# Graph neighbour aggregation layer followed by a gated feed-forward block

A Trainium2 kernel in raw Bass, and a series of changes to it. Each change is traced through the code, then its result is given.

The kernel handles 49 blocks of up to 128 nodes (`BLOCKS`) with one hand-scheduled program per engine. A first phase normalises x, multiplies it by the neighbour weights and stores the result in `table`; the main phase then walks `SLOTS` slots of `TICKS` ticks, in which rows are gathered by edge, summed into PSUM, combined with the node's own product, normalised and passed through up and down products listed in `FSTEPS`. The sync engine issues the loads, stores and fp16 transposes, the Pool engine gathers rows, the tensor engine multiplies, and the scalar and vector engines scale, normalise and split results into high and low halves. Buffers such as `xgroup`, `hsx`, `x1T`, `ystage` and `xj` are rings whose reuse is ordered by counting semaphores. The look-ahead of the statistics loop and the order of SP's DMAs decide how many transfers are in flight at once.

## The inputs

The reference program's inputs, by name, type and shape:

~~~text
x: float32 [6250, 512]
src: int32 [106250]
dst: int32 [106250]
L0_gnn_W_self: float32 [512, 512]
L0_gnn_b_self: float32 [512]
L0_gnn_W_neigh: float32 [512, 512]
L0_gnn_gamma: float32 [512]
L0_gnn_beta: float32 [512]
L0_gnn_alpha: float32 []
L0_ffn_w_gate: float32 [1408, 512]
L0_ffn_w_up: float32 [1408, 512]
L0_ffn_w_down: float32 [512, 1408]
~~~

## The kernel

This version passes the check below. Parts that the changes do not touch are left out, as marked.

~~~python
from contextlib import ExitStack
import numpy as np
import concourse.bass as bass
from concourse import mybir
ALU = mybir.AluOpType
ACT = mybir.ActivationFunctionType
F32 = mybir.dt.float32
F16 = mybir.dt.float16
I32 = mybir.dt.int32
AX = mybir.AxisListType
RMAX = bass.bass_isa.ReduceOp.max
P = 128
EPS = 1e-5
XSCALE = 1024.0
RSQRT_GUESS = float(0x5F1FFFF9 - (1 << 31))
RSQRT_FIRST, RSQRT_GAIN = 2.38924456, 0.703952253
EXPONENT_BITS = 0x7F800000
TWICE_BIAS_BITS = float(0x7F000000)
STEPS = 18
PER_LOAD = 3
LOADS = STEPS // PER_LOAD
TICKS = 18
BIG = float(1 << 17)
FAR = 20000.0
def after(eng, s, n):
    if n > 0:
        eng.wait_ge(s, n)
def build(nc, x, src, dst, W_self, b_self, W_neigh, gamma, beta, alpha, w_gate, w_up, w_down, out):
    N, D = x.shape
    E = src.shape[0]
    FFN = w_gate.shape[0]
    KT = D // P
    FT = FFN // P
    NG = FT * KT
    BLOCKS = -(-N // P)
    LAST = N - (BLOCKS - 1) * P
    PASS = STEPS * P
    EP = 125
    SEG = 17
    EROW = E // EP
    NSEG = EROW // SEG
    assert EP * NSEG * SEG == E
    GROUP = 7
    GROUPS = BLOCKS // GROUP
    assert GROUP * GROUPS == BLOCKS
    SIZE = [1] + [4] * 12
    FIRST = [sum(SIZE[:c]) for c in range(len(SIZE))]
    CHUNKS = len(SIZE)
    assert sum(SIZE) == BLOCKS
    WIDTH = [min(N - f * P, n * P) for f, n in zip(FIRST, SIZE)]
    CHUNK_OF = [c for c in range(CHUNKS) for _ in range(SIZE[c])]
    HELD_X, HELD_Y = 8, KT
    HELD = HELD_X + HELD_Y + FT
    HELD_BLOCKS = [7, 10, 12, 15, 18, 20, 23, 26, 28, 31, 34, 36] + list(range(BLOCKS - FT, BLOCKS))
    assert len(HELD_BLOCKS) == HELD
    NTH_HELD = {b: d for d, b in enumerate(HELD_BLOCKS)}
    LATER = [b for b in range(BLOCKS) if b not in NTH_HELD]
    NTH_LATER = {b: n for n, b in enumerate(LATER)}
    LATER_AT = [3, 6, 9, 12]
    HELD_IN = [6, 5, 4, 4, 4]
    HELD_FIRST = 5
    assert sum(HELD_IN) == HELD and HELD_BLOCKS[0] >= len(HELD_IN) + 2
    HELD_AT = {}
    d = 0
    for t, count in enumerate(HELD_IN):
        quarters = [(d + q // KT, q % KT) for q in range(count * KT)]
        ahead = HELD_FIRST * KT if t == 0 else 0
        HELD_AT[t, -1] = quarters[:ahead]
        rest = quarters[ahead:]
        if t == 1:
            HELD_AT[t, 0], rest = rest[:KT], rest[KT:]
        for n, quarter in enumerate(rest):
            HELD_AT.setdefault((t, 2 + n * 16 // len(rest)), []).append(quarter)
        d += count
    LANES = 6
    FROM_LANES = 5
    GROUPS_OF = {"up": KT, "down": FT, "own": KT, "out": 1}
    XJR, X1R = 2, 12
    sums_left = [(c, kind, i, w) for c in range(CHUNKS)
                 for kind, n in (("up", FT), ("down", 2)) for i in range(n) for w in range(2)]
    own_left = [b for b in LATER if b >= FROM_LANES]
    FSTEPS, BEFORE, in_bank, turn = [], {}, [None] * LANES, 0
    AT = {}
    PACE, EVEN = 38.0, 35.0
    READY_TICKS = {BLOCKS // 5: 20.8, CHUNKS - 1: 16.2}
    pos, own_free, outs_left = 5.12, [0] * (FROM_LANES + XJR - 1) + [5.6], []
    while sums_left or outs_left or any(in_bank):
        turn += 1
        for bank_of in range(LANES):
            if turn < bank_of:
                continue
            held_sums, g = in_bank[bank_of] or (None, 0)
# ... lines 93 to 107 left out
                    continue
                if held_sums:
                    BEFORE[job] = held_sums
                held_sums, g = job, 0
            c, kind, i, w = held_sums
            if c and (kind, i, g, w) == ("up", 0, 0, 0):
                pos = max(pos, FIRST[c] + SIZE[c] + 1 + READY_TICKS.get(c, 19.2) / TICKS, 7.1)
            t, k = int(pos), int((pos - int(pos)) * TICKS)
            AT.setdefault((t, k), []).append(len(FSTEPS))
            FSTEPS.append((c, kind, i, g, w, bank_of))
            in_bank[bank_of] = (held_sums, g + 1)
            if (kind, g) == ("own", KT - 1):
                own_free[NTH_LATER[i] + XJR] = pos + 0.25
            pos += (2 if kind == "own" else 1 if kind == "out" else 0.58 if c == 0 else SIZE[c] / 4) / (PACE if t < BLOCKS - FT else EVEN)
    assert not own_left
    SID = {key[:5]: s for s, key in enumerate(FSTEPS)}
    NSTEPS = len(FSTEPS)
    TAKES = {}
    for s, (c, kind, i, g, w, bank_of) in enumerate(FSTEPS):
        if kind == "down":
            TAKES.setdefault((c, g), s)
    for t in range(2, BLOCKS + 2):
        c = CHUNK_OF[t - 2]
        ups_of = [[at for at, steps in AT.items() for s in steps if FSTEPS[s][0] == n and FSTEPS[s][1] == "up"] for n in (c - 2, c)]
        assert c < 2 or max(ups_of[0]) < (t, 12), (t, max(ups_of[0]))
        assert min(ups_of[1]) >= ((t + 1, 1) if t < BLOCKS + 1 else (t, 16)), (t, min(ups_of[1]))
    SLOT_OF = {s: t for (t, k), steps in AT.items() for s in steps}
    def norm_tick(t):
        return 7 if t < BLOCKS + 1 else 4
    AGG_AT = [[] for _ in range(TICKS)]
    for j in range(STEPS):
        AGG_AT[2 + j * (TICKS - 2) // STEPS].append(j)
    def is_last(kind, g):
        return kind == "own" or g == GROUPS_OF[kind] - 1
    BY_VECTOR, NTH = {}, {}
    counts, products = [0, 0], 0
# ... lines 144 to 149 left out
    HIGH_AT = {SID[c, "up", f, KT - 1, 1] + 3: (c, f) for c in range(CHUNKS) for f in range(FT)}
    ends = [SID[c, "up", f, KT - 1, 1] for c in range(CHUNKS) for f in range(FT)]
    LOW_AT = {a + min(6, b - a - 1): divmod(u, FT) for u, (a, b) in enumerate(zip(ends, ends[2:] + [NSTEPS + 6] * 2))}
    DN_NTH = {key: n + 1 for n, key in enumerate(sorted(
# ... lines 154 to 157 left out
    LAST_DOWN = [max(SID[c, "down", i, FT - 1, w] for i in range(2) for w in range(2)) for c in range(CHUNKS)]
    assert len(HIGH_AT) == len(LOW_AT) == CHUNKS * FT and max(LOW_AT) < NSTEPS
    assert all(b - a > 3 for a, b in zip(ends, ends[2:]))
    AT_OF = {s: at for at, steps in AT.items() for s in steps}
# ... lines 162 to 167 left out
    TURN_AT, ADD_TICK = {}, {}
# ... lines 169 to 177 left out
    OUT_SID = {i: s for s, (c, kind, i, g, w, bank_of) in enumerate(FSTEPS) if kind == "out"}
    assert list(OUT_SID) == list(range(FIRST[-1], BLOCKS))
    ADD_AT = {}
# ... lines 181 to 183 left out
    SLOTS = max(AT)[0] + 1
    def last_use_of_x1T(c):
        return max(SID[c, "up", i, KT - 1, w] for i in range(FT) for w in range(2)) + 1
    def last_use_of_hT(c, f):
        return max(SID[c, "down", i, f, w] for i in range(2) for w in range(2)) + 1
    RANGES_FROM = 9
    LOAD_AHEAD = 19
    TILE_AT, TURN_TILE_AT = {}, {}
# ... lines 192 to 199 left out
    TILE_BLOCK = {n: at for at, tiles in TILE_AT.items() for n in tiles}
    PIECES = [(0, 0, 16), (0, 16, 28), (0, 28, NG)] + [(1, lo, min(lo + 8, NG)) for lo in range(0, NG, 8)] + [
        (2, FT * i, FT * i + FT) for i in range(KT)]
    PIECE_AT = {}
# ... lines 204 to 208 left out
    table = nc.dram_tensor("node_table", (BLOCKS * P, 2 * D), F16, kind="Internal").ap()
    own_rows = nc.dram_tensor("own_rows", ((BLOCKS + 1) * P, D), F32, kind="Internal").ap()
    BIAS = BLOCKS * P
    xnt_rows = nc.dram_tensor("xnt_rows", (BLOCKS * P, D), F32, kind="Internal").ap()
    src_pad = nc.dram_tensor("src_pad", (E + PASS,), I32, kind="Internal").ap()
    dst_pad = nc.dram_tensor("dst_pad", (E + PASS,), F32, kind="Internal").ap()
    with ExitStack() as ctx:
        def sb(name, shape, dt):
            return ctx.enter_context(nc.sbuf_tensor(name, shape, dt))
        def bank(name):
            return ctx.enter_context(nc.psum_tensor(name, [P, 512], F32))
        def sem(name):
            return ctx.enter_context(nc.semaphore(name))
# ... lines 222 to 229 left out
        HSR = 3
# ... lines 231 to 282 left out
        XLAST = rows32[:, 2 * GROUP]
# ... lines 284 to 291 left out
        hsxflat = hsx[:, :, :].rearrange("p a b -> p (a b)").bitcast(F16)
        wcmp = hsxflat[:, 0:4 * D].rearrange("p (n s g k) -> p n s g k", n=2, s=2, g=KT)
        absolutes = hsxflat[:, 7 * D:8 * D].rearrange("p (g k) -> p g k", g=KT)
        WTR = 3
        wtern = hsxflat[:, 4 * D:7 * D].rearrange("p (n g k) -> p n g k", n=WTR, g=KT)
        work16 = work[:, :, :].rearrange("p a b -> p (a b)").bitcast(F16).rearrange("p (a b) -> p a b", b=2 * D)
        YR = 6
        ystage = [work16[:, i] for i in range(3)] + [hsxflat[:, i * D:(i + 2) * D] for i in (8, 10)] + [x1[:, X1R - 1].bitcast(F16)]
        XTR = 6
        xnT_ring = [tile.rearrange("p (k n) -> p k n", k=KT) for i in range(3) for tile in (work[:, 3 + i], rows32[:, 15 + i])]
        held = [x1Tflat.bitcast(F32)[:, i * D:(i + 1) * D].rearrange("p (k n) -> p k n", k=KT) for i in range(HELD_X)]
        held += [yT[:, i, :].rearrange("p (k n) -> p k n", k=KT) for i in range(HELD_Y)]
        held += [hflat.bitcast(F32)[:, i * D:(i + 1) * D].rearrange("p (k n) -> p k n", k=KT) for i in range(FT)]
        def xb(i):
            return XLAST if i == BLOCKS - 1 else xgroup[(i // GROUP) % 3][:, i % GROUP]
        def xnT(i):
            return held[NTH_HELD[i]] if i in NTH_HELD else xnT_ring[NTH_LATER[i] % XTR]
# ... lines 309 to 313 left out
        YB = LANES
# ... lines 315 to 318 left out
        def nth_out(b):
            return (b % 2, b // 2) if b < BLOCKS - 2 else (2 + b % 2, 0)
        HSDR = 4
        hsd = [acc[:, i // 2, i % 2] for i in range(HSDR)]
        LOADED = [(0, 1), (1, 2), (2, 4), (4, 7)] + [(GROUP * g, GROUP * g + GROUP) for g in range(1, GROUPS)]
        STAT = LOADED
        ld_x = [sem(f"ld_x{g}") for g in range(6)]
        ROWS_R = 14
        ld_row = [sem(f"ld_row{i}") for i in range(ROWS_R)]
        ld_xlast, ld_dst, ld_pads, ld_const, ld_neigh, ld_self = (
            sem(n) for n in ("ld_xlast", "ld_dst", "ld_pads", "ld_const", "ld_neigh", "ld_self"))
        ld_w = [sem(f"ld_w{q}") for q in range(len(PIECES))]
        st_y = [sem(f"st_y{i}") for i in range(YR)]
        st_xt = [sem(f"st_xt{i}") for i in range(XTR)]
        st_bias = sem("st_bias")
        pool_c, pool_w, pool_rng, pool_max, pool_tern = (
# ... lines 335 to 362 left out
        def out_bank(b):
            return f_ps[FSTEPS[OUT_SID[b]][5]] if b in OUT_SID else side_ps
        EARLY = len(HELD_IN)
        def sums(b):
            return f_ps[0] if b < EARLY and b % 2 else agg_ps
        def held_bank(d):
            return f_ps[(2 + d) % 4] if d < HELD_FIRST else f_ps[2 + d % 2]
        def halves(b):
            return hsx[:, (b + 1) % HSR, 0:D].bitcast(F16).rearrange("p (a d) -> p a d", a=2)
        def turned_used(eng, b):
            if b < FROM_LANES:
                eng.wait_ge(p_own, NTH_LATER[b] + 1)
            else:
                eng.wait_ge(p_ff, SID[CHUNK_OF[b], "own", b, KT - 1, 0] + 1)
        def ups(c, f):
            return c * FT + f
        block_ctx = ctx.enter_context(nc.Block())
        @block_ctx.sync
        def _(sp):
            def load_x(g):
                lo, hi = LOADED[g]
                buf = xgroup[(lo // GROUP) % 3][:, lo % GROUP:lo % GROUP + hi - lo]
                sp.dma_start(buf, x[lo * P:hi * P, :].rearrange("(t p) d -> p t d", p=P)).then_inc(ld_x[g], 16)
            def load_block(b):
                sp.wait_ge(a_xn, b - 3 * GROUP + 1)
                if b >= 3 * GROUP + ROWS_R:
                    sp.wait_ge(v_stat, (b - ROWS_R) // GROUP + 4)
                sp.dma_start(xb(b), x[b * P:(b + 1) * P, :]).then_inc(ld_row[(b - 3 * GROUP) % ROWS_R], 16)
            by_tile = [w.rearrange("(i p) (g k) -> p i g k", p=P, k=P) for w in (w_gate, w_up, w_down)]
            def load_piece(q):
                w, lo, hi = PIECES[q]
                if w:
                    sp.wait_ge(v_cmp, (w - 1) * FT + (hi - 1) // KT + 1)
                groups = KT if w < 2 else FT
                sp.dma_start(wstage[:, lo:hi].rearrange("p (i g) k -> p i g k", g=groups),
                             by_tile[w][:, lo // groups:hi // groups]).then_inc(ld_w[q], 16)
# ... lines 399 to 405 left out
            def load_edges(b):
                if b >= 2:
                    sp.wait_ge(gathered[LOADS - 1], (b - 1) * 16 * PER_LOAD)
                    sp.wait_ge(v_dl, b - 1)
                at = sp.value_load(rangei[0:1, b:b + 1], min_val=0, max_val=E)
                sp.dma_start(idx[:, b % 2, :], src_pad[bass.ds(at, PASS)].rearrange("(p e) -> p e", p=P)).then_inc(
                    ld_idx[b % 2], 16)
                sp.dma_start(dstv[:, b % 2, :], dst_pad[bass.ds(at, PASS)].rearrange("(p e) -> p e", p=P)).then_inc(
                    ld_dv[b % 2], 16)
# ... lines 415 to 443 left out
            def store_table(i):
                sp.wait_ge(a_yhi, i + 1)
                sp.wait_ge(v_ylo, i + 1)
                sp.dma_start(table[i * P:(i + 1) * P, :], ystage[i % YR]).then_inc(st_y[i % YR], 16)
            def turn_weights(n):
                w, i = divmod(n, FT)
                sp.wait_ge(pool_tern, n + 1)
                if n == FT:
                    sp.wait_ge(v_rng, 1)
                sp.dma_start_transpose(tern[:, w, i * KT:(i + 1) * KT, :], wtern[:, n % WTR].rearrange("p g k -> p (g k)")).then_inc(
                    ld_tern[n % WTR], 16)
            def store_turned(i):
                n = NTH_LATER[i]
                sp.wait_ge(a_xnT, i + 1)
                sp.dma_start(xnt_rows[i * P:(i + 1) * P, :], xnT(i).rearrange("p k n -> p (k n)")).then_inc(st_xt[n % XTR], 16)
# ... lines 459 to 474 left out
            for i in range(XTR):
                sp.wait_ge(st_xt[i], 16 * len(range(i, len(LATER), XTR)))
            sp.wait_ge(st_bias, 16)
            for i in range(WTR):
                sp.wait_ge(ld_tern[i], 16 * len(range(i, 3 * FT, WTR)))
            def overflow():
                passes, blocks_ = sp.alloc_register("sp_passes"), sp.alloc_register("sp_blocks")
# ... lines 482 to 506 left out
                            sp.sem_inc(sp_turn, 1)
                            sp.reg_add(blocks_, blocks_, 1)
            overflow()
            def begun(b):
                at = sp.value_load(rangei[0:1, 3 * BLOCKS + 1 + b:3 * BLOCKS + 2 + b], min_val=0, max_val=BIAS)
                return own_rows[bass.ds(at, P), :]
            def turn_x1(b):
                c = CHUNK_OF[b]
                n = (b - FIRST[c]) * P
                if c >= 2:
                    sp.wait_ge(p_ff, last_use_of_x1T(c - 2))
                elif b == 0:
                    sp.wait_ge(p_sd, HELD_X)
                sp.wait_ge(a_hi1, b + 1)
                sp.wait_ge(v_lo1, b + 1)
                sp.dma_start_transpose(x1T[:, c % 2].rearrange("p a k n -> p (a k) n")[:, :, n:n + P],
                                       halves(b).rearrange("p a d -> p (a d)")).then_inc(ld_x1T, 16)
            def load_own(b):
                if b >= HSR:
                    sp.wait_ge(v_x1, b - HSR + 1)
                if b >= 4:
                    sp.wait_ge(ld_x1T, 16 * (b - 3))
                n = LAST if b == BLOCKS - 1 else P
                sp.dma_start(hsx[:, b % HSR, 0:D], own_rows[b * P:(b + 1) * P, :] if b in NTH_HELD else begun(b)).then_inc(
                    ld_own[b % HSR], 16)
                sp.dma_start(hsx[0:n, b % HSR, D:], x[b * P:b * P + n, :]).then_inc(ld_own[b % HSR], 16)
            def load_turned(b):
                n = NTH_LATER[b]
                if n >= XJR:
                    turned_used(sp, LATER[n - XJR])
                sp.dma_start(xj[:, n % XJR].rearrange("p k n -> p (k n)"), xnt_rows[b * P:(b + 1) * P, :]).then_inc(
                    ld_xj[n % XJR], 16)
            def load_held(d):
                after(sp, st_hsd[d % HSDR], 16 * (d // HSDR))
                sp.dma_start(hsd[d % HSDR], begun(HELD_BLOCKS[d])).then_inc(ld_hsd[d % HSDR], 16)
            def store_held(d):
                sp.wait_ge(v_hsd, d + 1)
                b = HELD_BLOCKS[d]
                sp.dma_start(own_rows[b * P:(b + 1) * P, :], hsd[d % HSDR]).then_inc(st_hsd[d % HSDR], 16)
            def next_held(d):
                store_held(d)
                if d >= 1 and d + HSDR - 1 < HELD:
                    load_held(d + HSDR - 1)
            def store_out(b):
                sp.wait_ge(v_out, b + 1)
                n = LAST if b == BLOCKS - 1 else P
                sp.dma_start(out[b * P:b * P + n, :], outb[nth_out(b)[0]][0:n]).then_inc(st_out[nth_out(b)[0]], 16)
# ... lines 554 to 560 left out
            for t in range(SLOTS):
# ... lines 562 to 564 left out
                if t == len(HELD_IN):
                    for i in range(HSDR):
                        sp.wait_ge(st_hsd[i], 16 * len(range(i, HELD, HSDR)))
                for k in range(TICKS):
                    for d, quarter in HELD_AT.get((t, k), ()):
# ... lines 570 to 573 left out
                    for s in AT.get((t, k), ()):
                        c, kind, i, g, w, bank_of = FSTEPS[s]
                        if (kind, g) == ("own", KT - 1) and NTH_LATER[i] + XJR < len(LATER):
                            load_turned(LATER[NTH_LATER[i] + XJR])
                        for b in ADD_AT.get(s, ()):
                            store_out(b)
                    if k == norm_tick(t) + 4 and 0 <= t - 2 < BLOCKS:
                        turn_x1(t - 2)
                    if k == 12 and t + 2 < BLOCKS:
                        load_edges(t + 2)
                    if k == 16 and t + 2 < BLOCKS:
                        load_own(t + 2)
                    if (t, k) in ADD_TICK:
                        store_out(ADD_TICK[t, k])
# ... lines 588 to 591 left out
        def _(pool):
# ... lines 593 to 611 left out
            def tern_tile(n):
                pool.wait_ge(v_cmp, n + 1)
                if n >= WTR:
                    pool.wait_ge(ld_tern[n % WTR], 16 * (n // WTR))
                pool.tensor_tensor(wtern[:, n % WTR], wcmp[:, n % 2, 0], wcmp[:, n % 2, 1], ALU.subtract).then_inc(pool_tern, 1)
# ... lines 617 to 628 left out
            for i in range(YR):
                pool.wait_ge(st_y[i], 16 * len(range(i, BLOCKS, YR)))
            for i in range(XTR):
                pool.wait_ge(st_xt[i], 16 * len(range(i, len(LATER), XTR)))
            def gather_load(of, load, s):
                for j in range(load * PER_LOAD, (load + 1) * PER_LOAD):
                    pool.indirect_dma_start(
                        out=rows[:, j, :], out_offset=None, in_=table[:, :],
                        in_offset=bass.IndirectOffsetOnAxis(ap=of[:, j:j + 1], axis=0)).then_inc(s, 16)
# ... lines 638 to 664 left out
        def _(pe):
            pe.sem_inc(o_used, 1)
            pe.wait_ge(pool_c, 4)
            def turn0(i):
                pe.wait_ge(a_xn, i + 1)
                after(pe, a_xnT, i - 1)
                for k in range(KT):
                    mm = pe.transpose(t_ps[i % 2][:, k * P:(k + 1) * P], xn[i % 3][:, k * P:(k + 1) * P], identf[:, :])
                mm.then_inc(p_t0, 1)
            def product(to, turned_rows, weight, k):
                return pe.matmul(to[:, :], turned_rows[:, k, :], weight[:, k, :], start=(k == 0), stop=(k == KT - 1),
                                 skip_group_check=True)
# ... lines 677 to 726 left out
            def weights_turned():
                for i in range(WTR):
                    pe.wait_ge(ld_tern[i], 16 * len(range(i, 3 * FT, WTR)))
            pe.wait_ge(v_rngi, 1)
            overflow()
            def degree(b):
                pe.wait_ge(v_degs, 3 * (b + 1))
                after(pe, v_inv, b)
                after(pe, v_out, turned_back[0])
                pe.matmul(side_ps[:, 0:1], degs[:, :], ones[:, 0:1], start=True, stop=True).then_inc(p_deg, 1)
            def sum_step(b, j):
                agg = sums(b)
                if j == 0:
                    pe.wait_ge(v_hot, b + 1)
                    after(pe, v_h0, b - 1 if b < EARLY else b)
                    if b == 1:
                        pe.wait_ge(v_hsd, HELD_FIRST)
                if j % PER_LOAD == 0:
                    pe.wait_ge(gathered[j // PER_LOAD], (b + 1) * 16 * PER_LOAD)
# ... lines 746 to 751 left out
            def held_part(d, k):
# ... lines 753 to 759 left out
                if k == KT - 1:
                    mm.then_inc(p_sd, 1)
            def own_part(b, k):
                n = NTH_LATER[b]
                if k == 0:
                    after(pe, v_own, n)
                    pe.wait_ge(ld_xj[n % XJR], 16 * (n // XJR + 1))
                mm = product(own_ps, xj[:, n % XJR], wself, k)
                if k == KT - 1:
                    mm.then_inc(p_own, 1)
            turned_back = [0]
            def turn_out(b, degrees):
# ... lines 772 to 781 left out
                for k in range(KT):
                    mm = pe.transpose(out_bank(b)[:, k * P:(k + 1) * P], yT[:, k, t * P:(t + 1) * P], identf[:, :])
                mm.then_inc(p_t4 if c < CHUNKS - 1 else p_ff, 1)
            def step(s):
                if s == 0:
                    weights_turned()
                c, kind, i, g, w, bank_of = FSTEPS[s]
                width = WIDTH[c]
                to = f_ps[bank_of][:, 0:width]
                up = kind == "up"
                if kind == "own" and g:
                    product(f_ps[bank_of], xj[:, NTH_LATER[i] % XJR], wself, g).then_inc(p_ff, 1)
                    return
                if g:
                    before = SID[c, kind, i, g - 1, w]
                    if BY_VECTOR[before]:
                        pe.wait_ge(v_scaled, NTH[before])
                    else:
                        pe.wait_ge(a_scaled, NTH[before])
                elif (c, kind, i, w) not in BEFORE:
                    pe.wait_ge(v_hsd, HELD if bank_of in (2, 3) else HELD_FIRST)
                    if bank_of == 0:
                        pe.wait_ge(v_h0, EARLY - EARLY % 2)
                    if bank_of == LANES - 1:
                        pe.wait_ge(v_own, FROM_LANES)
                else:
                    pc, pkind, pi, pw = BEFORE[c, kind, i, w]
                    if pkind == "own":
                        pe.wait_ge(v_own, NTH_LATER[pi] + 1)
                    elif pkind == "out":
                        pe.wait_ge(v_out, pi + 1)
                    elif pkind == "down":
                        if kind != "out":
                            pe.wait_ge(a_dn, DN_NTH[pc, pi, pw])
                    elif pw == 0:
                        pe.wait_ge(a_silu, ups(pc, pi) + 1)
                    else:
                        pe.wait_ge(v_h, ups(pc, pi) + 1)
                if kind == "out":
                    turn_out(i, BLOCKS)
                    return
                if kind == "own":
                    pe.wait_ge(ld_xj[NTH_LATER[i] % XJR], 16 * (NTH_LATER[i] // XJR + 1))
                    product(f_ps[bank_of], xj[:, NTH_LATER[i] % XJR], wself, g).then_inc(p_ff, 1)
                    return
                if up:
                    if g == 0 and w == 0 and i == 0:
                        last = FIRST[c] + SIZE[c]
                        pe.wait_ge(ld_x1T, 16 * last)
                    lhs = tern[:, w, i * KT + g, :]
                    parts = [x1T[:, c % 2, part, g, 0:width] for part in range(2)]
                else:
                    if s == TAKES[c, g]:
                        pe.wait_ge(v_hlo, ups(c, g) + 1)
                    lhs = tern[:, 2, (2 * i + w) * FT + g, :]
                    parts = [hT[:, part, g, 0:width] for part in range(2)]
                pe.matmul(to, lhs, parts[0], start=g == 0, stop=False, skip_group_check=True)
                pe.matmul(to, lhs, parts[1], start=False, stop=True, skip_group_check=True).then_inc(p_ff, 1)
            pe.wait_ge(v_scl, 1)
            pe.wait_ge(ld_self, 16 * KT)
# ... lines 842 to 861 left out
        def _(act):
            def stat_group(i):
                return next(g for g, (lo, hi) in enumerate(STAT) if i < hi)
            def normalised(i):
                act.wait_ge(v_stat, stat_group(i) + 1)
                after(act, p_t0, i - 2)
                act.activation(xn[i % 3], xb(i), ACT.Identity, bias=nmr[:, i:i + 1], scale=rstd[:, i:i + 1]).then_inc(a_xn, 1)
            def turned(i):
                act.wait_ge(p_t0, i + 1)
# ... lines 871 to 875 left out
                elif NTH_HELD[i] >= HELD_X + HELD_Y:
                    act.wait_ge(v_cmp, 2 * FT + NTH_HELD[i] - HELD_X - HELD_Y + 1)
                act.activation(xnT(i).rearrange("p k n -> p (k n)"), t_ps[i % 2][:, :], ACT.Copy).then_inc(a_xnT, 1)
            def y_high(i):
                act.wait_ge(p_y, i + 1)
                after(act, st_y[i % YR], 16 * (i // YR))
                if i == 0:
                    act.wait_ge(v_osc, 1)
                act.activation(ystage[i % YR][:, 0:D], y_ps[i % YB][:, :], ACT.Copy, scale=osc[:, 0:1]).then_inc(a_yhi, 1)
            def add_absolutes(n):
                w, i = divmod(n, FT)
# ... lines 887 to 909 left out
            def step(s):
                c, kind, i, g, w, bank_of = FSTEPS[s]
                width = WIDTH[c]
                ps = f_ps[bank_of][:, 0:width]
                up = kind == "up"
                j = i * KT + g if up else (2 * i + w) * FT + g
                if not is_last(kind, g):
                    if not BY_VECTOR[s]:
                        act.wait_ge(p_ff, s + 1)
                        act.activation(ps, ps, ACT.Copy, scale=ratio[:, w if up else 2, j:j + 1]).then_inc(a_scaled, 1)
                elif up and w == 0:
                    u = ups(c, i)
                    act.wait_ge(p_ff, s + 1)
                    after(act, v_h, u - 1)
                    if u == 0:
                        for n in range(HSDR):
                            act.wait_ge(st_hsd[n], 16 * len(range(n, HELD, HSDR)))
                    act.activation(acc[:, 0, u % 2, 0:width], ps, ACT.Silu, scale=scl[:, 0, j:j + 1]).then_inc(a_silu, 1)
                elif kind == "down" and not (c == CHUNKS - 1 and w):
                    act.wait_ge(p_ff, s + 1)
                    after(act, p_t4, FIRST[c])
                    act.activation(yT[:, 2 * i + w, 0:width], ps, ACT.Copy, scale=scl[:, 2, j:j + 1]).then_inc(a_dn, 1)
                if s in HIGH_AT:
                    hc, f = HIGH_AT[s]
                    u, width = ups(hc, f), WIDTH[hc]
                    act.wait_ge(v_h, u + 1)
                    if hc:
                        act.wait_ge(p_ff, last_use_of_hT(hc - 1, f))
                    else:
                        act.wait_ge(p_sd, HELD)
                    act.activation(hT[:, 0, f, 0:width], acc[:, 1, u % 2, 0:width], ACT.Copy).then_inc(a_hi, 1)
            def residual(b):
                act.wait_ge(ld_own[b % HSR], 32 * (b // HSR + 1))
                act.activation(hsx[:, b % HSR, D:], hsx[:, b % HSR, D:], ACT.Identity, bias=nmr[:, b:b + 1],
                               scale=rstd1[:, b:b + 1]).then_inc(a_xx, 1)
            def slope(b):
                act.wait_ge(v_t2, b + 1)
                after(act, v_xx, b)
                act.activation(neg, t2, ACT.Relu, scale=-1.0).then_inc(a_neg, 1)
            def norm_x1(b):
                act.wait_ge(v_n1, b + 1)
                after(act, v_lo1, b)
                act.activation(x1s, x1[:, b % X1R], ACT.Identity, bias=nmn[:, 0:1], scale=rsn[:, 1:2]).then_inc(a_x1s, 1)
            def high_x1(b):
                act.wait_ge(a_x1s, b + 1)
                act.wait_ge(v_h0, min(b + 2, BLOCKS))
                act.activation(halves(b)[:, 0], x1s, ACT.Copy, scale=XSCALE).then_inc(a_hi1, 1)
            for t in range(SLOTS):
                for k in range(TICKS):
                    for s in AT.get((t, k), ()):
                        step(s)
                    if k == 4 and t < BLOCKS:
                        residual(t)
                    if k == norm_tick(t) and 0 <= t - 2 < BLOCKS:
                        norm_x1(t - 2)
                    if k == 9 and 0 <= t - 1 < BLOCKS:
                        slope(t - 1)
                    if k == norm_tick(t) + 1 and 0 <= t - 2 < BLOCKS:
                        high_x1(t - 2)
        @block_ctx.vector
        def _(dve):
            dve.sem_inc(o_sum, 1)
            linked = [0]
            def link(ins):
                ins.then_inc(v_pro, 1)
                linked[0] += 1
                dve.wait_ge(v_pro, linked[0])
            def block_stats(b):
                src_ = xb(b)
                link(dve.bn_stats(st6p[:, :], src_))
                link(dve.bn_aggr(mv[:, b, :], st6p[:, :]))
            def group_scales(lo, hi):
# ... lines 982 to 994 left out
                dve.scalar_tensor_tensor(out=nmr[:, lo:hi], in0=mv[:, lo:hi, 0], scalar=-1.0, in1=y, op0=ALU.mult,
                                         op1=ALU.mult).then_inc(v_stat, 1)
            def largest_weight():
                dve.wait_ge(ld_neigh, 16)
                dve.tensor_reduce(wmax[:, 0:1], wneigh.rearrange("p k d -> p (k d)"), AX.X, ALU.max,
                                  apply_absolute_value=True).then_inc(v_wmax, 1)
            def table_scale():
                dve.wait_ge(pool_w, 1)
                link(dve.tensor_scalar(fsc[:, 0, :], wmaxa[:, :], 1e-30, None, ALU.max))
                link(dve.reciprocal(fsc[:, 1, :], fsc[:, 0, :]))
                link(dve.tensor_scalar(fsc[:, 2, :].bitcast(I32), fsc[:, 1, :].bitcast(I32), EXPONENT_BITS, None, ALU.bitwise_and))
                link(dve.tensor_scalar(osc[:, :], fsc[:, 2, :], 2.0 ** 6, None, ALU.mult))
                dve.sem_inc(v_osc, 1)
            def y_low(i):
                dve.wait_ge(a_yhi, i + 1)
                dve.scalar_tensor_tensor(out=ystage[i % YR][:, D:2 * D], in0=y_ps[i % YB][:, :], scalar=osc[:, 0:1],
                                         in1=ystage[i % YR][:, 0:D], op0=ALU.mult, op1=ALU.subtract).then_inc(v_ylo, 1)
            def over_blocks(v):
                return v[0:EP, None, :].broadcast_to((EP, BLOCKS, NSEG))
            def over_segs(v):
                return v[0:EP, :, None].broadcast_to((EP, BLOCKS, NSEG))
            def edge_ranges(i):
# ... lines 1017 to 1040 left out
                if i == RANGES_FROM + 7:
                    dve.tensor_reduce(ranges[0:EP, BLOCKS:2 * BLOCKS], hit[1], AX.X, ALU.max).then_inc(v_rng, 1)
                if i == RANGES_FROM + 15:
                    dve.wait_ge(pool_rng, 1)
# ... lines 1045 to 1070 left out
            def largest_scales():
                dve.tensor_reduce(fmax[:, 0:1], scl[:, 0, :], AX.X, ALU.max)
                dve.tensor_reduce(fmax[:, 1:2], scl[:, 1, :], AX.X, ALU.max).then_inc(v_fmax, 1)
            def hidden_scale():
                dve.wait_ge(pool_max, 1)
# ... lines 1076 to 1094 left out
            def count_edges(b):
                dve.wait_ge(v_hot, b + 1)
                after(dve, p_deg, b)
                for lo, hi in ((0, 44), (44, 88), (88, P)):
                    with nc.allow_low_precision(reason="whole numbers up to STEPS"):
                        dve.tensor_reduce(degs[:, lo:hi], hot[:, b % 2, lo:hi, :], AX.X, ALU.add).then_inc(v_degs, 1)
                    yield
            for b in range(2):
                dve.wait_ge(ld_x[b], 16)
                block_stats(b)
                group_scales(b, b + 1)
            dve.wait_ge(ld_x[2], 16)
            block_stats(2)
            block_stats(3)
            group_scales(2, 4)
            largest_weight()
            dve.wait_ge(ld_x[3], 16)
            for b in range(4, GROUP):
                block_stats(b)
            group_scales(4, GROUP)
            table_scale()
            done = GROUP
            for i in range(BLOCKS):
                upto = min(i + 14, GROUP + 2 * (i + 1), BLOCKS)
                for b in range(done, upto):
                    if b == BLOCKS - 1:
                        dve.wait_ge(ld_xlast, 16)
                    elif b >= 3 * GROUP:
                        dve.wait_ge(ld_row[(b - 3 * GROUP) % ROWS_R], 16 * ((b - 3 * GROUP) // ROWS_R + 1))
                    elif b % GROUP == 0:
                        dve.wait_ge(ld_x[b // GROUP + 3], 16)
                    block_stats(b)
                    if b % GROUP == GROUP - 1:
                        group_scales(b - GROUP + 1, b + 1)
                done = upto
                for n in TILE_AT.get(i, ()):
# ... lines 1131 to 1148 left out
            def overflow():
# ... lines 1150 to 1153 left out
                with dve.If(any_ > 0):
                    with dve.Fori(0, BLOCKS) as b:
                        beyond = dve.value_load(rangei[0:1, bass.ds(b + 2 * BLOCKS, 1)], min_val=0, max_val=E)
                        with dve.If(beyond > 0):
# ... lines 1158 to 1168 left out
                            dve.wait_ge(o_agg, m + 1)
                            dve.tensor_scalar(inv[:, 0:1], own_ps[:, 0:1], 1.0, osc[:, 0:1], ALU.max, ALU.mult).then_inc(o_inv, 1)
                            dve.wait_ge(o_inv, m * 2 + 1)
                            dve.reciprocal(inv[:, 1:2], inv[:, 0:1]).then_inc(o_inv, 1)
# ... lines 1173 to 1178 left out
            def chain(ins):
                ins.then_inc(v_chain, 1)
                chained[0] += 1
            def chain_done():
                after(dve, v_chain, chained[0])
            def degree_ratio(b):
                dve.wait_ge(p_deg, b + 1)
                after(dve, v_h0, b - 1)
                chain_done()
                chain(dve.tensor_scalar(inv[:, 2:3], side_ps[:, 0:1], 1.0, osc[:, 0:1], ALU.max, ALU.mult))
                chain_done()
                dve.reciprocal(inv[:, b % 2:b % 2 + 1], inv[:, 2:3]).then_inc(v_inv, 1)
            def held_own(d):
                dve.wait_ge(p_sd, d + 1)
                dve.wait_ge(ld_hsd[d % HSDR], 16 * (d // HSDR + 1))
                dve.tensor_tensor(hsd[d % HSDR], held_bank(d)[:, :], hsd[d % HSDR], ALU.add).then_inc(v_hsd, 1)
            def add_own(b):
                turned_used(dve, b)
                dve.wait_ge(ld_own[b % HSR], 32 * (b // HSR + 1))
                own_ = hsx[:, b % HSR, 0:D]
                in_bank_ = own_ps if b < FROM_LANES else f_ps[FSTEPS[SID[CHUNK_OF[b], "own", b, 0, 0]][5]]
                dve.tensor_tensor(own_, in_bank_[:, :], own_, ALU.add).then_inc(v_own, 1)
            def add_out(b):
                i, n = nth_out(b)
                if b in OUT_SID:
                    dve.wait_ge(p_ff, OUT_SID[b] + 1)
                else:
                    dve.wait_ge(p_t4, b + 1)
                after(dve, st_out[i], 16 * n)
                dve.tensor_tensor(outb[i], out_bank(b)[:, :], x1[:, b % X1R], ALU.add).then_inc(v_out, 1)
            def step(s):
                c, kind, i, g, w, bank_of = FSTEPS[s]
                width = WIDTH[c]
                ps = f_ps[bank_of][:, 0:width]
                up = kind == "up"
                j = i * KT + g if up else (2 * i + w) * FT + g
                if not is_last(kind, g):
                    if BY_VECTOR[s]:
                        dve.wait_ge(p_ff, s + 1)
                        dve.tensor_scalar(ps, ps, ratio[:, w if up else 2, j:j + 1], None, ALU.mult).then_inc(v_scaled, 1)
                elif up and w == 1:
                    u = ups(c, i)
                    dve.wait_ge(p_ff, s + 1)
                    dve.wait_ge(a_silu, u + 1)
                    after(dve, a_hi, u - 1)
                    after(dve, v_hlo, u - 1)
                    dve.scalar_tensor_tensor(out=acc[:, 1, u % 2, 0:width], in0=ps, scalar=scl[:, 1, j:j + 1],
                                             in1=acc[:, 0, u % 2, 0:width], op0=ALU.mult, op1=ALU.mult).then_inc(v_h, 1)
                elif kind == "down" and c == CHUNKS - 1 and w:
                    dve.wait_ge(p_ff, s + 1)
                    dve.wait_ge(p_t4, FIRST[c])
                    dve.tensor_scalar(yT[:, 2 * i + w, 0:width], ps, scl[:, 2, j:j + 1], None, ALU.mult).then_inc(v_dn, 1)
                if (kind, g) == ("own", KT - 1):
                    add_own(i)
                if s in LOW_AT:
                    lc, f = LOW_AT[s]
                    u, width = ups(lc, f), WIDTH[lc]
                    dve.wait_ge(a_hi, u + 1)
                    dve.tensor_tensor(hT[:, 1, f, 0:width], acc[:, 1, u % 2, 0:width], hT[:, 0, f, 0:width],
                                      ALU.subtract).then_inc(v_hlo, 1)
            def low_x1(b):
                dve.wait_ge(a_hi1, b + 1)
                dve.scalar_tensor_tensor(out=halves(b)[:, 1], in0=x1s, scalar=XSCALE, in1=halves(b)[:, 0], op0=ALU.mult,
                                         op1=ALU.subtract).then_inc(v_lo1, 1)
            def norms(t):
                b, b2 = t - 1, t - 2
# ... lines 1245 to 1247 left out
                if first:
# ... lines 1249 to 1255 left out
                    dve.scalar_tensor_tensor(out=h, in0=agg[:, :], scalar=inv[:, b % 2:b % 2 + 1], in1=own_[:, 0:D], op0=ALU.mult,
                                             op1=ALU.add).then_inc(v_h0, 1)
                    yield
                    dve.wait_ge(v_h0, b + 1)
                    chain(dve.bn_stats(st6[:, 0, :], h))
                    yield
# ... lines 1262 to 1329 left out
            for t in range(SLOTS):
# ... lines 1331 to 1333 left out
                part = norms(t)
                for k in range(TICKS):
                    for s in AT.get((t, k), ()):
                        step(s)
                        for b in ADD_AT.get(s, ()):
                            add_out(b)
                    if k == norm_tick(t) + 3 and 0 <= t - 2 < BLOCKS:
                        low_x1(t - 2)
                    if (t, k) in ADD_TICK:
                        add_out(ADD_TICK[t, k])
                    next(part, None)
                    if t == BLOCKS + 1:
                        next(part, None)
                    if k == 9 and 0 < t < BLOCKS:
                        degree_ratio(t)
                    if k == 16 and t in NTH_LATER and t < FROM_LANES:
                        add_own(t)
                    for d, quarter in HELD_AT.get((t, k), ()):
                        if quarter == KT - 1:
# ... lines 1353 to 1355 left out
_INS = ["x", "src", "dst", "L0_gnn_W_self", "L0_gnn_b_self", "L0_gnn_W_neigh", "L0_gnn_gamma", "L0_gnn_beta",
        "L0_gnn_alpha", "L0_ffn_w_gate", "L0_ffn_w_up", "L0_ffn_w_down"]
def kernel(**inputs):
# ... lines 1359 to 1362 left out
    for name in _INS:
# ... lines 1364 to 1367 left out
        args.append(nc.dram_tensor(f"in_{name}", a.shape, mybir.dt.from_np(a.dtype), kind="ExternalInput").ap())
    shape = np.shape(inputs["x"])
    args.append(nc.dram_tensor("out_nodes", shape, F32, kind="ExternalOutput").ap())
# ... lines 1371 to 1374 left out
~~~

## The check

Each version is built for the chip and then run in the instruction-level simulator with its race detector on. The run must end, and the outputs must be finite and agree with the reference within bounds. A version can fail by a data race (a PSUM bank conflict among them), a semaphore race, a deadlock, NaN or inf, wrong values, a read of memory that it has not written, or a refusal by the build. The simulator fills memory that was never written with NaN and refuses most reads of bytes that still belong to an earlier tile.

## Change 1, to the kernel above

This one passes the check and is taken as given; some later changes start from it.

~~~diff
--- before.py
+++ after.py
@@ -322,9 +322,7 @@
         hsd = [acc[:, i // 2, i % 2] for i in range(HSDR)]
         LOADED = [(0, 1), (1, 2), (2, 4), (4, 7)] + [(GROUP * g, GROUP * g + GROUP) for g in range(1, GROUPS)]
         STAT = LOADED
-        ld_x = [sem(f"ld_x{g}") for g in range(6)]
-        ROWS_R = 14
-        ld_row = [sem(f"ld_row{i}") for i in range(ROWS_R)]
+        ld_x = [sem(f"ld_x{g}") for g in range(len(LOADED))]
         ld_xlast, ld_dst, ld_pads, ld_const, ld_neigh, ld_self = (
             sem(n) for n in ("ld_xlast", "ld_dst", "ld_pads", "ld_const", "ld_neigh", "ld_self"))
         ld_w = [sem(f"ld_w{q}") for q in range(len(PIECES))]
@@ -385,9 +383,7 @@
                 sp.dma_start(buf, x[lo * P:hi * P, :].rearrange("(t p) d -> p t d", p=P)).then_inc(ld_x[g], 16)
             def load_block(b):
                 sp.wait_ge(a_xn, b - 3 * GROUP + 1)
-                if b >= 3 * GROUP + ROWS_R:
-                    sp.wait_ge(v_stat, (b - ROWS_R) // GROUP + 4)
-                sp.dma_start(xb(b), x[b * P:(b + 1) * P, :]).then_inc(ld_row[(b - 3 * GROUP) % ROWS_R], 16)
+                sp.dma_start(xb(b), x[b * P:(b + 1) * P, :]).then_inc(ld_x[b // GROUP + 3], 16)
             by_tile = [w.rearrange("(i p) (g k) -> p i g k", p=P, k=P) for w in (w_gate, w_up, w_down)]
             def load_piece(q):
                 w, lo, hi = PIECES[q]
@@ -510,22 +506,23 @@
             def begun(b):
                 at = sp.value_load(rangei[0:1, 3 * BLOCKS + 1 + b:3 * BLOCKS + 2 + b], min_val=0, max_val=BIAS)
                 return own_rows[bass.ds(at, P), :]
-            def turn_x1(b):
+            def turn_x1(b, part):
                 c = CHUNK_OF[b]
                 n = (b - FIRST[c]) * P
-                if c >= 2:
-                    sp.wait_ge(p_ff, last_use_of_x1T(c - 2))
-                elif b == 0:
-                    sp.wait_ge(p_sd, HELD_X)
-                sp.wait_ge(a_hi1, b + 1)
-                sp.wait_ge(v_lo1, b + 1)
-                sp.dma_start_transpose(x1T[:, c % 2].rearrange("p a k n -> p (a k) n")[:, :, n:n + P],
-                                       halves(b).rearrange("p a d -> p (a d)")).then_inc(ld_x1T, 16)
+                if part == 0:
+                    sp.wait_ge(a_hi1, b + 1)
+                    if c >= 2:
+                        sp.wait_ge(p_ff, last_use_of_x1T(c - 2))
+                    elif b == 0:
+                        sp.wait_ge(p_sd, HELD_X)
+                else:
+                    sp.wait_ge(v_lo1, b + 1)
+                sp.dma_start_transpose(x1T[:, c % 2, part, :, n:n + P], halves(b)[:, part]).then_inc(ld_x1T, 16)
             def load_own(b):
                 if b >= HSR:
                     sp.wait_ge(v_x1, b - HSR + 1)
                 if b >= 4:
-                    sp.wait_ge(ld_x1T, 16 * (b - 3))
+                    sp.wait_ge(ld_x1T, 32 * (b - 3))
                 n = LAST if b == BLOCKS - 1 else P
                 sp.dma_start(hsx[:, b % HSR, 0:D], own_rows[b * P:(b + 1) * P, :] if b in NTH_HELD else begun(b)).then_inc(
                     ld_own[b % HSR], 16)
@@ -577,8 +574,9 @@
                             load_turned(LATER[NTH_LATER[i] + XJR])
                         for b in ADD_AT.get(s, ()):
                             store_out(b)
-                    if k == norm_tick(t) + 4 and 0 <= t - 2 < BLOCKS:
-                        turn_x1(t - 2)
+                    for part in range(2):
+                        if k == 9 + 2 * part and 0 <= t - 2 < BLOCKS:
+                            turn_x1(t - 2, part)
                     if k == 12 and t + 2 < BLOCKS:
                         load_edges(t + 2)
                     if k == 16 and t + 2 < BLOCKS:
@@ -827,7 +825,7 @@
                 if up:
                     if g == 0 and w == 0 and i == 0:
                         last = FIRST[c] + SIZE[c]
-                        pe.wait_ge(ld_x1T, 16 * last)
+                        pe.wait_ge(ld_x1T, 32 * last)
                     lhs = tern[:, w, i * KT + g, :]
                     parts = [x1T[:, c % 2, part, g, 0:width] for part in range(2)]
                 else:
@@ -1115,12 +1113,12 @@
             table_scale()
             done = GROUP
             for i in range(BLOCKS):
-                upto = min(i + 14, GROUP + 2 * (i + 1), BLOCKS)
+                upto = min(i + 11, GROUP + 2 * (i + 1), BLOCKS)
                 for b in range(done, upto):
                     if b == BLOCKS - 1:
                         dve.wait_ge(ld_xlast, 16)
                     elif b >= 3 * GROUP:
-                        dve.wait_ge(ld_row[(b - 3 * GROUP) % ROWS_R], 16 * ((b - 3 * GROUP) // ROWS_R + 1))
+                        dve.wait_ge(ld_x[b // GROUP + 3], 16 * (b % GROUP + 1))
                     elif b % GROUP == 0:
                         dve.wait_ge(ld_x[b // GROUP + 3], 16)
                     block_stats(b)
~~~

## Change 2, on top of change 1

~~~diff
--- before.py
+++ after.py
@@ -66,11 +66,8 @@
         quarters = [(d + q // KT, q % KT) for q in range(count * KT)]
         ahead = HELD_FIRST * KT if t == 0 else 0
         HELD_AT[t, -1] = quarters[:ahead]
-        rest = quarters[ahead:]
-        if t == 1:
-            HELD_AT[t, 0], rest = rest[:KT], rest[KT:]
-        for n, quarter in enumerate(rest):
-            HELD_AT.setdefault((t, 2 + n * 16 // len(rest)), []).append(quarter)
+        for n, quarter in enumerate(quarters[ahead:]):
+            HELD_AT.setdefault((t, 2 + n * 16 // len(quarters[ahead:])), []).append(quarter)
         d += count
     LANES = 6
     FROM_LANES = 5
@@ -82,8 +79,7 @@
     FSTEPS, BEFORE, in_bank, turn = [], {}, [None] * LANES, 0
     AT = {}
     PACE, EVEN = 38.0, 35.0
-    READY_TICKS = {BLOCKS // 5: 20.8, CHUNKS - 1: 16.2}
-    pos, own_free, outs_left = 5.12, [0] * (FROM_LANES + XJR - 1) + [5.6], []
+    pos, own_free, outs_left = 5.12, [0] * (FROM_LANES + XJR), []
     while sums_left or outs_left or any(in_bank):
         turn += 1
         for bank_of in range(LANES):
@@ -111,7 +107,7 @@
                 held_sums, g = job, 0
             c, kind, i, w = held_sums
             if c and (kind, i, g, w) == ("up", 0, 0, 0):
-                pos = max(pos, FIRST[c] + SIZE[c] + 1 + READY_TICKS.get(c, 19.2) / TICKS, 7.1)
+                pos = max(pos, FIRST[c] + SIZE[c] + 1 + 19.2 / TICKS, 7.1)
             t, k = int(pos), int((pos - int(pos)) * TICKS)
             AT.setdefault((t, k), []).append(len(FSTEPS))
             FSTEPS.append((c, kind, i, g, w, bank_of))
@@ -130,10 +126,8 @@
         c = CHUNK_OF[t - 2]
         ups_of = [[at for at, steps in AT.items() for s in steps if FSTEPS[s][0] == n and FSTEPS[s][1] == "up"] for n in (c - 2, c)]
         assert c < 2 or max(ups_of[0]) < (t, 12), (t, max(ups_of[0]))
-        assert min(ups_of[1]) >= ((t + 1, 1) if t < BLOCKS + 1 else (t, 16)), (t, min(ups_of[1]))
+        assert min(ups_of[1]) >= (t + 1, 1), (t, min(ups_of[1]))
     SLOT_OF = {s: t for (t, k), steps in AT.items() for s in steps}
-    def norm_tick(t):
-        return 7 if t < BLOCKS + 1 else 4
     AGG_AT = [[] for _ in range(TICKS)]
     for j in range(STEPS):
         AGG_AT[2 + j * (TICKS - 2) // STEPS].append(j)
@@ -295,8 +289,8 @@
         WTR = 3
         wtern = hsxflat[:, 4 * D:7 * D].rearrange("p (n g k) -> p n g k", n=WTR, g=KT)
         work16 = work[:, :, :].rearrange("p a b -> p (a b)").bitcast(F16).rearrange("p (a b) -> p a b", b=2 * D)
-        YR = 6
-        ystage = [work16[:, i] for i in range(3)] + [hsxflat[:, i * D:(i + 2) * D] for i in (8, 10)] + [x1[:, X1R - 1].bitcast(F16)]
+        YR = 5
+        ystage = [work16[:, i] for i in range(3)] + [hsxflat[:, i * D:(i + 2) * D] for i in (8, 10)]
         XTR = 6
         xnT_ring = [tile.rearrange("p (k n) -> p k n", k=KT) for i in range(3) for tile in (work[:, 3 + i], rows32[:, 15 + i])]
         held = [x1Tflat.bitcast(F32)[:, i * D:(i + 1) * D].rearrange("p (k n) -> p k n", k=KT) for i in range(HELD_X)]
@@ -825,7 +819,7 @@
                 if up:
                     if g == 0 and w == 0 and i == 0:
                         last = FIRST[c] + SIZE[c]
-                        pe.wait_ge(ld_x1T, 32 * last)
+                        pe.wait_ge(ld_x1T, 16 * last)
                     lhs = tern[:, w, i * KT + g, :]
                     parts = [x1T[:, c % 2, part, g, 0:width] for part in range(2)]
                 else:
@@ -958,11 +952,11 @@
                         step(s)
                     if k == 4 and t < BLOCKS:
                         residual(t)
-                    if k == norm_tick(t) and 0 <= t - 2 < BLOCKS:
+                    if k == 7 and 0 <= t - 2 < BLOCKS:
                         norm_x1(t - 2)
                     if k == 9 and 0 <= t - 1 < BLOCKS:
                         slope(t - 1)
-                    if k == norm_tick(t) + 1 and 0 <= t - 2 < BLOCKS:
+                    if k == 8 and 0 <= t - 2 < BLOCKS:
                         high_x1(t - 2)
         @block_ctx.vector
         def _(dve):
@@ -1335,13 +1329,11 @@
                         step(s)
                         for b in ADD_AT.get(s, ()):
                             add_out(b)
-                    if k == norm_tick(t) + 3 and 0 <= t - 2 < BLOCKS:
+                    if k == 10 and 0 <= t - 2 < BLOCKS:
                         low_x1(t - 2)
                     if (t, k) in ADD_TICK:
                         add_out(ADD_TICK[t, k])
                     next(part, None)
-                    if t == BLOCKS + 1:
-                        next(part, None)
                     if k == 9 and 0 < t < BLOCKS:
                         degree_ratio(t)
                     if k == 16 and t in NTH_LATER and t < FROM_LANES:
~~~

The change removes the special timing of held quarters, READY_TICKS, own_free's entry of 5.6 and norm_tick, cuts ystage to five buffers, and has the PE wait for 16 * last on ld_x1T. Two things are to be checked: whether that ld_x1T wait guarantees both halves of every block in the chunk, and whether the recomputed FSTEPS order leaves every own product's load_turned issuable before it is awaited.

Each `turn_x1(b, part)` issues one transpose with `.then_inc(ld_x1T, 16)`, so a block adds 32, and `load_own` still counts `32 * (b - 3)`. The PE's line is now `pe.wait_ge(ld_x1T, 16 * last)`. Chunk 1 has FIRST 1 and SIZE 4, so `last` is 5 and the wait is 80, while blocks 0 to 4 post 160. Five transposes, those of blocks 0 and 1 and the high half of block 2, already meet it.

The PE's first up product of chunk 1 reads `x1T[:, 1, 0, 0, 0:512]`. Columns 384 to 511 are block 4's high half, written by the ninth transpose, which SP issues in slot 6 at k = 9. The step's own position, 7.1 or later, orders nothing across queues; the count does, and it is half of what is needed. The matmul can read `x1T` while that transpose is still writing it.

From n = 7 on (the earlier loads stand in lines left out) the own products are sound: SP issues `load_turned(LATER[n])` at the last own step of `LATER[n - XJR]`, and `turned_used` waits for just that step.

Verdict: it fails with a data race.

Result: the version failed with a data race.

~~~text
RaceCondition: Single-core race (core 0)
READ(x1T) without proper synchronization with prior op WRITE(x1T) that updates ld_x1T to 144, but this READ only waited on ld_x1T >= 128. The prior op is SDMA packets on HWDGE queue of SP (qSPDynamicHW) engines 0,1,2,3,4,5,6,7,8,9,10,11,12,13,14,15 (#264 on engine 0).
Prior Instruction I-1196 :  SP DmaTransposeAnt wait:S[a_hi1]>=5 out=[dt.float16@x1T_set+4480:[[8192, 128], [512, 4], [1, 128]]] in=[dt.float16@hsx_set+4096:[[6144, 128], [1, 512]]] tile_src_rows=16 tile_src_cols=128  update:S[ld_x1T]+=16
Current Instruction I-7387 :  PE Matmult wait:S[ld_x1T]>=80 out=[dt.float32@f_ps4_set:[[512, 128], [1, 512]]] in=[dt.float16@x1T_set+4096:[[8192, 128], [1, 512]], dt.float16@tern_set:[[16896, 128], [1, 128]]] start_tensor_calc=True stop_tensor_calc=False tile_size=(128, 128) tile_position=(0, 0) 
~~~

## Change 3, on top of change 1

~~~diff
--- before.py
+++ after.py
@@ -322,7 +322,9 @@
         hsd = [acc[:, i // 2, i % 2] for i in range(HSDR)]
         LOADED = [(0, 1), (1, 2), (2, 4), (4, 7)] + [(GROUP * g, GROUP * g + GROUP) for g in range(1, GROUPS)]
         STAT = LOADED
-        ld_x = [sem(f"ld_x{g}") for g in range(len(LOADED))]
+        ld_x = [sem(f"ld_x{g}") for g in range(6)]
+        ROWS_R = 14
+        ld_row = [sem(f"ld_row{i}") for i in range(ROWS_R)]
         ld_xlast, ld_dst, ld_pads, ld_const, ld_neigh, ld_self = (
             sem(n) for n in ("ld_xlast", "ld_dst", "ld_pads", "ld_const", "ld_neigh", "ld_self"))
         ld_w = [sem(f"ld_w{q}") for q in range(len(PIECES))]
@@ -383,7 +385,9 @@
                 sp.dma_start(buf, x[lo * P:hi * P, :].rearrange("(t p) d -> p t d", p=P)).then_inc(ld_x[g], 16)
             def load_block(b):
                 sp.wait_ge(a_xn, b - 3 * GROUP + 1)
-                sp.dma_start(xb(b), x[b * P:(b + 1) * P, :]).then_inc(ld_x[b // GROUP + 3], 16)
+                if b >= 3 * GROUP + ROWS_R:
+                    sp.wait_ge(v_stat, (b - ROWS_R) // GROUP + 4)
+                sp.dma_start(xb(b), x[b * P:(b + 1) * P, :]).then_inc(ld_row[(b - 3 * GROUP) % ROWS_R], 16)
             by_tile = [w.rearrange("(i p) (g k) -> p i g k", p=P, k=P) for w in (w_gate, w_up, w_down)]
             def load_piece(q):
                 w, lo, hi = PIECES[q]
@@ -575,7 +579,7 @@
                         for b in ADD_AT.get(s, ()):
                             store_out(b)
                     for part in range(2):
-                        if k == 9 + 2 * part and 0 <= t - 2 < BLOCKS:
+                        if k == norm_tick(t) + 2 + 2 * part and 0 <= t - 2 < BLOCKS:
                             turn_x1(t - 2, part)
                     if k == 12 and t + 2 < BLOCKS:
                         load_edges(t + 2)
@@ -1113,12 +1117,12 @@
             table_scale()
             done = GROUP
             for i in range(BLOCKS):
-                upto = min(i + 11, GROUP + 2 * (i + 1), BLOCKS)
+                upto = min(i + 14, GROUP + 2 * (i + 1), BLOCKS)
                 for b in range(done, upto):
                     if b == BLOCKS - 1:
                         dve.wait_ge(ld_xlast, 16)
                     elif b >= 3 * GROUP:
-                        dve.wait_ge(ld_x[b // GROUP + 3], 16 * (b % GROUP + 1))
+                        dve.wait_ge(ld_row[(b - 3 * GROUP) % ROWS_R], 16 * ((b - 3 * GROUP) // ROWS_R + 1))
                     elif b % GROUP == 0:
                         dve.wait_ge(ld_x[b // GROUP + 3], 16)
                     block_stats(b)
~~~

The change brings back the ld_row ring with its v_stat wait, returns the look-ahead to 14, and ties the split turn_x1 to norm_tick(t). Two things are to be checked: whether each ld_row semaphore has one load in flight and its v_stat wait can be met, and whether ld_x1T waits of 32 per block cover both transposes before halves(b) is overwritten or x1T read.

Blocks 21 to 34 take the 14 semaphores `ld_row[(b - 3 * GROUP) % ROWS_R]` once; 35 to 47 take the first 13 again. A second load waits for `v_stat` at `(b - ROWS_R) // GROUP + 4`, which the DVE posts after it has awaited 16 on that semaphore for block b - 14. So one load is in flight on each, and 32 means the second. These waits are for 7 and 8: statistics through block 34, whose loads wait only for `a_xn` up to 14. The ring, its waits and the look-ahead of 14 are again those of the kernel above, which passes.

A block's two transposes, both on SP, add 32. `load_own(b)` refills the place of `halves(b - 4)`. It stands in slot b - 2 at k = 16, after both transposes of block b - 4 and before those of b - 3, so `32 * (b - 3)` is everything issued so far. The same wait in `load_own(last + 3)` holds back `turn_x1(last, 0)`, so the PE's `32 * last` counts no later block; the final chunk's 1568 is the total. In slot 50, ticks 6 and 8 follow `high_x1` at 5 and `low_x1` at 7.

Verdict: it passes the check.

Result: the version passed the check.

## Change 4, to the kernel above

~~~diff
--- before.py
+++ after.py
@@ -322,9 +322,7 @@
         hsd = [acc[:, i // 2, i % 2] for i in range(HSDR)]
         LOADED = [(0, 1), (1, 2), (2, 4), (4, 7)] + [(GROUP * g, GROUP * g + GROUP) for g in range(1, GROUPS)]
         STAT = LOADED
-        ld_x = [sem(f"ld_x{g}") for g in range(6)]
-        ROWS_R = 14
-        ld_row = [sem(f"ld_row{i}") for i in range(ROWS_R)]
+        ld_x = [sem(f"ld_x{g}") for g in range(len(LOADED))]
         ld_xlast, ld_dst, ld_pads, ld_const, ld_neigh, ld_self = (
             sem(n) for n in ("ld_xlast", "ld_dst", "ld_pads", "ld_const", "ld_neigh", "ld_self"))
         ld_w = [sem(f"ld_w{q}") for q in range(len(PIECES))]
@@ -385,9 +383,7 @@
                 sp.dma_start(buf, x[lo * P:hi * P, :].rearrange("(t p) d -> p t d", p=P)).then_inc(ld_x[g], 16)
             def load_block(b):
                 sp.wait_ge(a_xn, b - 3 * GROUP + 1)
-                if b >= 3 * GROUP + ROWS_R:
-                    sp.wait_ge(v_stat, (b - ROWS_R) // GROUP + 4)
-                sp.dma_start(xb(b), x[b * P:(b + 1) * P, :]).then_inc(ld_row[(b - 3 * GROUP) % ROWS_R], 16)
+                sp.dma_start(xb(b), x[b * P:(b + 1) * P, :]).then_inc(ld_x[b // GROUP + 3], 16)
             by_tile = [w.rearrange("(i p) (g k) -> p i g k", p=P, k=P) for w in (w_gate, w_up, w_down)]
             def load_piece(q):
                 w, lo, hi = PIECES[q]
@@ -1120,7 +1116,7 @@
                     if b == BLOCKS - 1:
                         dve.wait_ge(ld_xlast, 16)
                     elif b >= 3 * GROUP:
-                        dve.wait_ge(ld_row[(b - 3 * GROUP) % ROWS_R], 16 * ((b - 3 * GROUP) // ROWS_R + 1))
+                        dve.wait_ge(ld_x[b // GROUP + 3], 16 * (b % GROUP + 1))
                     elif b % GROUP == 0:
                         dve.wait_ge(ld_x[b // GROUP + 3], 16)
                     block_stats(b)
~~~

The change replaces the ld_row ring and its v_stat wait with one ld_x semaphore per group, counted 16 per row, keeping the look-ahead of 14. Two things are to be checked: whether ld_x[b // GROUP + 3] at 16 * (b % GROUP + 1) can only mean block b has landed, and whether the a_xn wait alone keeps load_block(b) from overwriting rows of xb(b) still needed.

`LOADED` has ten entries, and `ld_x[6]` now counts blocks 21 to 27, 16 for each `load_block(b)`. Block 24 is the fourth load, released at `a_xn` of 4; block 27 is the seventh, released at 7. `normalised(6)` needs `v_stat` of 4, posted before the DVE's loop over `i`. The DVE comes to block 24 at i = 11, where `upto` is min(25, 31, 49), and waits for 64.

The Trainium skill's page on DMA bandwidth and descriptors asks for one semaphore per in-flight slot, because each of 16 engines adds 1 on its own. Twelve engines at four, one at seven through block 27 and three at three give 64 as well as sixteen at four. The wait can therefore pass on block 27's increments while part of block 24 is missing, and `block_stats(24)` reads rows that still hold block 3.

Overwriting is in order: `xb(b)` reuses block b - 21, and `a_xn` of b - 20 follows `normalised(b - 21)`, which itself waited for that block's statistics in `v_stat`.

Verdict: it fails with a semaphore race.

Result: the version failed with a semaphore race.

~~~text
SemaphoreRace: DVE (I-19916) waits for semaphore $106 ld_x6 >= 64, which can be met by SP (I-103) (incremented it to 64) and also by SP (I-130) (incremented it to 112): on hardware the wait may pass after either.
~~~
